# A change to a kernel

A Trainium2 kernel in raw Bass. Each change is traced through the code before it is run; then its result is given, and at the end why.

## The inputs

From the reference program:

~~~python
kernel_name = 'mk_conv_preact_d4_conv_nchw512_r2_dc5b54'
~~~

The reference program's inputs, by name, type and shape:

~~~text
x: float32 [32, 256, 28, 28]
L0_conv_gate_w: float32 [8, 256]
L0_conv_gate_b: float32 [8]
L0_conv_expert_w: float32 [8, 256, 256]
L1_conv_dw_w: float32 [256, 1, 3, 3]
L1_conv_dw_b: float32 [256]
L1_conv_bn1_g: float32 [256]
L1_conv_bn1_b: float32 [256]
L1_conv_bn1_m: float32 [256]
L1_conv_bn1_v: float32 [256]
L1_conv_pw_w: float32 [256, 256, 1, 1]
L1_conv_pw_b: float32 [256]
L1_conv_bn2_g: float32 [256]
L1_conv_bn2_b: float32 [256]
L1_conv_bn2_m: float32 [256]
L1_conv_bn2_v: float32 [256]
L2_conv_Wqkv: float32 [256, 768]
L2_conv_bqkv: float32 [768]
L2_conv_Wln: float32 [256, 256]
L2_conv_bln: float32 [256]
~~~

## The kernel

This version passes the check below. Parts that the changes do not touch are left out, as marked.

~~~python
from contextlib import ExitStack
import concourse.bass as bass
from concourse import mybir
ALU = mybir.AluOpType
ACT = mybir.ActivationFunctionType
F32 = mybir.dt.float32
F32R = mybir.dt.float32r
BF16 = mybir.dt.bfloat16
AX = mybir.AxisListType
P = 128
IMAGES = 32
C = 256
J = C // P
H = W = 28
HW = H * W
HALF = HW // 2
EXPERTS = 8
GROUP = C // 32
TAPS = 9
PH, PW = H + 2, W + 2
TOK = 112
M = HW // TOK
BOX_STEPS = 4
MIX_SLOTS = 4
UNROLL = 2
STAGES = 7
PARAMS = ["dw_b", "pw_b", "b_ln", "b_v", "bn1_g", "bn1_b", "bn1_m", "bn1_v", "bn2_g", "bn2_b", "bn2_m", "bn2_v"]
GN_EPS = 1e-5
BN_EPS = 1e-5
DW_THRESH = 4.0
PW_THRESH = 0.001
DIV_EPS = 1e-7
NORM_EPS = 1e-12
GN_SQ, GN_VAR, GN_R, GN_DONE = 1, 2, 3, 4
class Image:
    def __init__(self, pair, offset):
        self.pair, self.offset = pair, offset
    def __sub__(self, n):
        return Image(self.pair, self.offset - n)
    def __add__(self, n):
        return Image(self.pair, self.offset + n)
# ... lines 42 to 46 left out
    def odd(self):
        return self.offset % 2
    @property
    def active(self):
        return self.pair is not None or 0 <= self.offset < IMAGES
    @property
    def first(self):
        return self.pair is None and self.offset == 0
    @property
    def started(self):
        return self.pair is not None or self.offset >= 0
class Count:
    def __init__(self, sem, per=1):
        self.sem, self.per = sem, per
    def at(self, image, count=None):
        return image.times(self.per, self.per if count is None else count)
class DmaCount:
    def __init__(self, sems):
        self.sems = sems
    def of(self, image):
        return self.sems[image.odd]
    def at(self, image):
        turn = 16 * (image.offset // 2 + 1)
        return turn if image.pair is None else image.pair * 16 + turn
def build(nc, x, gate_wT, gate_b, expert_wT, dw_w, channel_params, pw_wT, w_qk, b_qk, w_vT, w_ln, group_mean, ident, out):
    with ExitStack() as ctx:
        def sb(name, shape, dt=F32):
            return ctx.enter_context(nc.sbuf_tensor(name, shape, dt))
        def sem(name):
            return ctx.enter_context(nc.semaphore(name))
        def sig(name, per=1):
            return Count(sem(name), per)
# ... lines 79 to 90 left out
        ones = sb("ones", [P, P])
# ... lines 92 to 108 left out
        x2 = sb("x2", [P, 2, J, HW])
        xn2 = sb("xn2", [P, J, HW])
        xn2_parts = sb("xn2_parts", [P, 2, J, HW], F32R)
        q2 = sb("q2", [TOK, M, C])
        k2 = sb("k2", [TOK, M, C])
        junk = sb("junk", [P, M * C], BF16)
        ksq = sb("ksq", [TOK, 2, C])
        ksum = sb("ksum", [TOK, 2, C])
        xT = sb("xT", [TOK, M, C])
        kx_parts = sb("kx_parts", [P, 2, J, C], F32R)
        attn_parts = sb("attn_parts", [P, 2, J, C], F32R)
        qT_parts = sb("qT_parts", [P, 2, J, HW], F32R)
        x3 = sb("x3", [P, 2, J, HW])
        x3pad = sb("x3pad", [P, J, PH, PW])
# ... lines 123 to 144 left out
        hmax = sb("hmax", [P, J])
        hmask = sb("hmask", [P, J])
        ymax = sb("ymax", [P, J])
        ymask = sb("ymask", [P, J])
        qk_sum = sb("qk_sum", [TOK, 2, M])
        qk_rec = sb("qk_rec", [TOK, 2, M])
        q_nsq = sb("q_nsq", [TOK, M])
        q_norm = sb("q_norm", [TOK, M])
        q_alpha = sb("q_alpha", [TOK, 3, M])
        k_norm = sb("k_norm", [P, J])
        k_inv = sb("k_inv", [P, 2, J])
        k_row = sb("k_row", [1, C])
        conv_ps = ctx.enter_context(nc.psum_tensor("conv_ps", [P, 4, 512], F32))
        tile_ps = ctx.enter_context(nc.psum_tensor("tile_ps", [P, 3, 512], F32))
        small_ps = ctx.enter_context(nc.psum_tensor("small_ps", [P, 512], F32))
        held = {name: sem(f"held_{name}") for name in ("dve", "pool", "sp")}
        def hold(eng, name):
            eng.sem_inc(held[name], 1)
        gate_loaded = sem("gate_loaded")
# ... lines 164 to 194 left out
        xn2_ready = sig("xn2_ready", J)
        xn2_hi = sig("xn2_hi", J)
        xn2_lo = sig("xn2_lo", J)
        qk_mm = sig("qk_mm", M)
        q2_ready = sig("q2_ready", M)
        k2_ready = sig("k2_ready", M)
        rec_step = sig("rec_step", 2)
        kn_ready = sig("kn_ready", M)
        q4_ready = sig("q4_ready", M)
        q_root = sig("q_root")
        alpha_step = sig("alpha_step", 3)
        qa_ready = sig("qa_ready", M)
        ksum_step = sig("ksum_step", 3 * M - 2)
        xT_mm = sig("xT_mm", 4)
        xT_ready = sig("xT_ready", 4)
        kx_mm = sig("kx_mm")
        kx_hi = sig("kx_hi")
        kx_lo = sig("kx_lo")
        ksum_mm = sig("ksum_mm")
        ksum_read = sig("ksum_read", 2)
        kinv_step = sig("kinv_step", 2)
        attn_w_mm = sig("attn_w_mm")
        attn_hi = sig("attn_hi", J)
        attn_lo = sig("attn_lo", J)
        qT_mm = sig("qT_mm", 4)
        qT_hi = sig("qT_hi", 4)
        qT_lo = sig("qT_lo", 4)
# ... lines 222 to 228 left out
        out_dram = out.rearrange("b (j p) h w -> b p j (h w)", p=P)
        def half(j):
            return slice(j * P, (j + 1) * P)
        def split(tile):
            return tile.rearrange("p (a n) -> p a n", a=2)
# ... lines 234 to 240 left out
        def conv_banks(j):
            return conv_ps[:, 2 * j:2 * j + 2, 0:HALF]
        def run(eng, step):
            first, last = 8, IMAGES - 2
            for t in range(-1, first):
                step(Image(None, t))
            with eng.Fori(first // UNROLL, last // UNROLL) as pair:
                for u in range(UNROLL):
                    step(Image(pair, u))
            for t in range(last, IMAGES + STAGES - 2):
                step(Image(None, t))
        PAIRS = [[2 * b, 2 * b + 1] if 2 * b + 1 < M else [2 * b] for b in range(4)]
        QUADS = [(j, ms) for j in range(J) for ms in ([0, 1, 2, 3], [4, 5, 6])]
        TAP_TURNS = [(0, 0)] + [turn for n in range(1, TAPS) for turn in ((0, n), (1, n - 1))] + [(1, TAPS - 1)]
# ... lines 255 to 270 left out
        GATE_LOADED, LOADED, EXPERTS_LOADED = 16 * len(gate_loads), 16 * len(loads), 16 * EXPERTS
        @block.sync
        def _(sp):
# ... lines 274 to 281 left out
            def step(t):
                Z, F = t + 1, t - 5
                if Z.active and (Z.pair is not None or Z.offset > 0):
                    if (Z - 2).active:
                        sp.wait_ge(x1_ready.sem, x1_ready.at(Z - 2))
                        hold(sp, "sp")
                    sp.dma_start(x0[:, Z.odd], x_dram[Z.times(1)]).then_inc(x_loaded.of(Z), 16)
                if F.active:
                    sp.wait_ge(x4_ready.sem, x4_ready.at(F))
                    sp.dma_start(out_dram[F.times(1)], x3[:, F.odd]).then_inc(stored.of(F), 16)
# ... lines 292 to 295 left out
        def _(pe):
            def setup():
                pe.wait_ge(w_loaded, LOADED)
                for i in range(J):
                    for d in range(J):
                        mm = nc.tensor.matmul(tile_ps[:, 0, i * C:(i + 1) * C], wvT_sb[:, d, half(i)],
                                              wln_sb[:, d, :], start=(d == 0), stop=(d == J - 1))
                mm.then_inc(setup_pe, 1)
                for o in range(J):
                    for d in range(J):
                        mm = nc.tensor.matmul(tile_ps[:, 1, o:o + 1], wln_sb[:, d, half(o)], bv_col[:, d:d + 1],
                                              start=(d == 0), stop=(d == J - 1))
                for d in range(J):
                    mm = nc.tensor.matmul(tile_ps[0:1, 2, 0:C], bv_col[:, d:d + 1], wln_sb[:, d, :],
                                          start=(d == 0), stop=(d == J - 1))
                mm.then_inc(setup_pe, 1)
            def setup_done():
                pe.wait_ge(setup_dve, SETUP_DVE)
                pe.wait_ge(bias_moved, 48)
            pe.wait_ge(gate_loaded, GATE_LOADED)
            pe.wait_ge(setup_pool, SETUP_POOL)
            def wait_free(*readers):
                for img, count, k in readers:
                    if img.active:
                        pe.wait_ge(count.sem, count.at(img, k))
                        return
            def group_means(Z, A, C_, E):
                if A.active:
                    pe.wait_ge(gate_step.sem, gate_step.at(A, 4))
                elif A.started:
                    pe.wait_ge(gn_read.sem, gn_read.at(A))
                if Z.active:
                    pe.wait_ge(gn_sums[0].sem, gn_sums[0].at(Z))
                for img, layer, made in ((A, 1, x1_ready), (C_, 2, x2_ready), (E, 3, x3_ready)):
                    if img.active:
                        pe.wait_ge(made.sem, made.at(img))
                        pe.wait_ge(gn_sums[layer].sem, gn_sums[layer].at(img))
                nc.tensor.matmul(small_ps[:, 0:16], gmean[:], gn_in[:].rearrange("p l n -> p (l n)"), start=True,
                                 stop=True).then_inc(gn_mm.sem, 1)
            def gate_logits(A):
                pe.wait_ge(gn_read.sem, gn_read.at(A))
                pe.wait_ge(gate_step.sem, gate_step.at(A, 3))
                for j in range(J):
                    mm = nc.tensor.matmul(small_ps[:, 0:EXPERTS], ones[:], gate_in[:, j, :], start=(j == 0),
                                          stop=(j == J - 1))
                mm.then_inc(gate_mm.sem, 1)
            def conv_tile(j, parts, first=True, last=True):
                for i, (wt, act) in enumerate(parts):
                    for a in range(2):
                        mm = nc.tensor.matmul(conv_ps[:, 2 * j + a, 0:HALF], wt[:, half(j)],
                                              act[:, a * HALF:(a + 1) * HALF],
                                              start=(first and i == 0), stop=(last and i == len(parts) - 1),
                                              skip_group_check=True)
                return mm
            def by_parts(wt, act):
                return [(wt[:, u, i, :], act[:, v, i, :]) for i in range(J) for u, v in ((0, 0), (0, 1), (1, 0))]
            def q_to_channels(E, banks):
                pe.wait_ge(qa_ready.sem, qa_ready.at(E))
                before = [[], [], [(E, kx_lo, 1)], [(E, qT_lo, 1)]]
                for n in banks:
                    j, ms = QUADS[n]
                    wait_free(*before[n])
                    for s, m in enumerate(ms):
                        mm = nc.tensor.transpose(tile_ps[:, QT_BANK[n], s * TOK:(s + 1) * TOK], q2[:, m, half(j)],
                                                 idn[0:TOK, 0:TOK])
                    mm.then_inc(qT_mm.sem, 1)
            def to_tokens(b, bank, source):
                for s, m in enumerate(PAIRS[b]):
                    for i in range(J):
                        mm = nc.tensor.transpose(tile_ps[0:TOK, bank, s * C + i * P:s * C + (i + 1) * P],
                                                 source[:, i, m * TOK:(m + 1) * TOK], idn[:])
                return mm
            def key_sums(E):
                wait_free((E, qT_lo, 2))
                pe.wait_ge(ksum_step.sem, ksum_step.at(E))
                bank = tile_ps[:, KSUM_BANK, :]
                nc.tensor.matmul(bank[0:1, 0:C], ones[0:TOK, 0:1], ksum[:, 0, :], start=True, stop=True)
                for c in range(J):
                    mm = nc.tensor.matmul(bank[:, C + c:C + c + 1], ksum[:, 1, half(c)], ones[0:TOK, 0:1],
                                          start=True, stop=True)
                mm.then_inc(ksum_mm.sem, 1)
            def attention_weights(E):
                wait_free((E, qT_lo, 3))
                pe.wait_ge(kx_lo.sem, kx_lo.at(E))
                pe.wait_ge(ksum_read.sem, ksum_read.at(E))
                for c in range(J):
                    dst = tile_ps[:, ATTN_BANK, c * C:(c + 1) * C]
                    nc.tensor.matmul(dst, k_row[:, half(c)], bv_ln[:], start=True, stop=False)
                    for i in range(J):
                        for u, v in ((0, 0), (0, 1), (1, 0)):
                            mm = nc.tensor.matmul(dst, kx_parts[:, u, i, half(c)], w_out[:, v, i, :], start=False,
                                                  stop=(i == J - 1 and u == 1))
                mm.then_inc(attn_w_mm.sem, 1)
            def value_out(B, D, E, F, j):
                wait_free((B, x1_ready, j + 1), (D, y_ready, j + 1), (F, x3_ready, j + 1))
                conv_tile(j, by_parts(w_out, xn2_parts), last=False).then_inc(value_mm.sem, 1)
            def attention_out(E, j):
                pe.wait_ge(attn_lo.sem, attn_lo.at(E))
                pe.wait_ge(qT_lo.sem, qT_lo.at(E))
                conv_tile(j, by_parts(attn_parts, qT_parts), first=False).then_inc(attn_mm.sem, 1)
            def pointwise(C_):
                pe.wait_ge(h_ready.sem, h_ready.at(C_))
                pe.wait_ge(pw_masked_ready.sem, pw_masked_ready.at(C_))
                for j in range(J):
                    wait_free((C_ - 2, x3_ready, j + 1), (C_ + 1, x1_ready, j + 1))
                    conv_tile(j, [(pw_masked[:, i, :], h[:, C_.odd, i, :]) for i in range(J)]).then_inc(pw_mm.sem, 1)
            def queries_keys(D):
                pe.wait_ge(xn2_lo.sem, xn2_lo.at(D))
                before = [[(D - 1, attn_lo, J)], [(D, xT_ready, 3)], [(D, xT_ready, 4)]
                          ] + [[(D, k2_ready, m - 2)] for m in range(3, M)]
                for m in range(M):
                    wait_free(*before[m])
                    bank = tile_ps[0:TOK, QK_BANK[m], :]
                    nc.tensor.matmul(bank, ones3[:], bqk3[:], start=True, stop=False)
                    for i in range(J):
                        for u, v in ((0, 0), (0, 1), (1, 0)):
                            mm = nc.tensor.matmul(bank, xn2_parts[:, u, i, m * TOK:(m + 1) * TOK], wqk[:, v, i, :],
                                                  start=False, stop=(i == J - 1 and u == 1))
                    mm.then_inc(qk_mm.sem, 1)
            def x2_to_tokens(D, E, banks):
                pe.wait_ge(xn2_ready.sem, xn2_ready.at(D))
                before = [[(E, qT_lo, 4)], [(E, ksum_read, 2)], [(D, xT_ready, 1)], [(D, xT_ready, 2)]]
                for b in banks:
                    wait_free(*before[b])
                    to_tokens(b, XT_BANK[b], xn2).then_inc(xT_mm.sem, 1)
            def mixed_conv(A):
                pe.wait_ge(xn0_ready.sem, xn0_ready.at(A))
                pe.wait_ge(mix_step.sem, mix_step.at(A))
                for j in range(J):
                    wait_free((A - 2, y_ready, j + 1), (A - 1, x1_ready, j + 1))
                    conv_tile(j, [(mixed[:, i * C:(i + 1) * C], xn0[:, i, :]) for i in range(J)]
                              ).then_inc(conv0_mm.sem, 1)
            def keys_x(D):
                pe.wait_ge(kn_ready.sem, kn_ready.at(D))
                pe.wait_ge(xT_ready.sem, xT_ready.at(D))
                for i in range(J):
                    for m in range(M):
                        mm = nc.tensor.matmul(tile_ps[:, KX_BANK, i * C:(i + 1) * C], xT[:, m, half(i)], k2[:, m, :],
                                              start=(m == 0), stop=(m == M - 1))
                mm.then_inc(kx_mm.sem, 1)
            def step(t):
                Z, A, B, C_, D, E, F = (t + 1 - n for n in range(STAGES))
                if E.active:
                    for j in range(J):
                        value_out(B, D, E, F, j)
                    q_to_channels(E, range(3))
                if A.active:
                    gate_logits(A)
                if t.first:
                    setup()
                if E.active:
                    q_to_channels(E, range(3, 4))
                    key_sums(E)
                if D.active:
                    x2_to_tokens(D, E, range(1))
                if E.active:
                    attention_weights(E)
                if D.active:
                    x2_to_tokens(D, E, range(1, 3))
                if E.active:
                    attention_out(E, 0)
                if D.active:
                    x2_to_tokens(D, E, range(3, 4))
                if E.active:
                    attention_out(E, 1)
                if D.active:
                    queries_keys(D)
                if C_.active:
                    pointwise(C_)
                if A.active:
                    mixed_conv(A)
                if t.first:
                    setup_done()
                if D.active:
                    keys_x(D)
                if t.pair is not None or t.offset < IMAGES + STAGES - 3:
                    group_means(Z, A, C_, E)
            run(pe, step)
        @block.vector
        def _(dve):
            setup = [0]
            def did(ins):
# ... lines 478 to 622 left out
            def box_sums(F, steps):
                for n in steps:
# ... lines 625 to 629 left out
                    dst, a, b = box_operands(0, n)
                    nc.vector.tensor_tensor(dst, a, b, ALU.add).then_inc(box_step[0].sem, 1)
            def make_x4(F):
                for j in range(J):
                    dve.wait_ge(box_step[j].sem, box_step[j].at(F))
                    x4 = x3[:, F.odd, j, :].rearrange("p (h w) -> p h w", w=W)
                    nc.vector.scalar_tensor_tensor(x4, x3pad[:, j, 1:1 + H, 1:1 + W], 1.0 / TAPS, x4, ALU.mult,
                                                   ALU.add).then_inc(x4_ready.sem, 1)
            def q_low(E):
                for n, (j, ms) in enumerate(QUADS):
                    cols = slice(ms[0] * TOK, (ms[-1] + 1) * TOK)
                    dve.wait_ge(qT_hi.sem, qT_hi.at(E, n + 1))
                    nc.vector.tensor_tensor(qT_parts[:, 1, j, cols], tile_ps[:, QT_BANK[n], 0:len(ms) * TOK],
                                            qT_parts[:, 0, j, cols].bitcast(F32), ALU.subtract).then_inc(qT_lo.sem, 1)
            def key_norms(E):
                dve.wait_ge(ksum_read.sem, ksum_read.at(E))
                nc.vector.tensor_scalar(k_inv[:, 0, :], k_norm[:], NORM_EPS, None, ALU.max).then_inc(kinv_step.sem, 1)
                dve.wait_ge(kinv_step.sem, kinv_step.at(E, 1))
                nc.vector.reciprocal(k_inv[:, 1, :], k_inv[:, 0, :]).then_inc(kinv_step.sem, 1)
            def attention_weights_low(E):
                dve.wait_ge(attn_hi.sem, attn_hi.at(E))
                for c in range(J):
                    nc.vector.scalar_tensor_tensor(attn_parts[:, 1, c, :], tile_ps[:, ATTN_BANK, c * C:(c + 1) * C],
                                                   k_inv[:, 1, c:c + 1], attn_parts[:, 0, c, :].bitcast(F32),
                                                   ALU.mult, ALU.subtract).then_inc(attn_lo.sem, 1)
            def x2_low(D):
                for j in range(J):
                    dve.wait_ge(xn2_hi.sem, xn2_hi.at(D, j + 1))
                    nc.vector.tensor_tensor(xn2_parts[:, 1, j, :], xn2[:, j, :], xn2_parts[:, 0, j, :].bitcast(F32),
                                            ALU.subtract).then_inc(xn2_lo.sem, 1)
            def reciprocal_sums(D):
                dve.wait_ge(k2_ready.sem, k2_ready.at(D))
                nc.vector.tensor_scalar(qk_rec[:], qk_sum[:], DIV_EPS, None, ALU.add).then_inc(rec_step.sem, 1)
                dve.wait_ge(rec_step.sem, rec_step.at(D, 1))
                nc.vector.reciprocal(qk_rec[:], qk_rec[:]).then_inc(rec_step.sem, 1)
            def q_scales(D):
                dve.wait_ge(q_root.sem, q_root.at(D))
                nc.vector.tensor_scalar(q_alpha[:, 0, :], q_norm[:], NORM_EPS, None, ALU.max).then_inc(alpha_step.sem, 1)
                dve.wait_ge(alpha_step.sem, alpha_step.at(D, 1))
                nc.vector.reciprocal(q_alpha[:, 1, :], q_alpha[:, 0, :]).then_inc(alpha_step.sem, 1)
                dve.wait_ge(alpha_step.sem, alpha_step.at(D, 2))
                nc.vector.scalar_tensor_tensor(q_alpha[:, 2, :], q_alpha[:, 1, :], float(HW) ** -0.5, qk_rec[:, 0, :],
                                               ALU.mult, ALU.mult).then_inc(alpha_step.sem, 1)
            def kx_low(E):
                dve.wait_ge(kx_hi.sem, kx_hi.at(E))
                nc.vector.tensor_tensor(kx_parts[:, 1], tile_ps[:, KX_BANK, :].rearrange("p (i c) -> p i c", i=J),
                                        kx_parts[:, 0].bitcast(F32), ALU.subtract).then_inc(kx_lo.sem, 1)
            def step(t):
                Z, A, B, C_, D, E, F = (t + 1 - n for n in range(STAGES))
# ... lines 679 to 732 left out
        def _(act):
            def setup():
                act.wait_ge(setup_dve, SETUP_BN)
                nc.scalar.activation(bn_shift[:], bn_tmp[:], ACT.Sqrt).then_inc(setup_act, 1)
                for k in range(3):
                    act.dma_start(bqk3[k:k + 1, :], bqk_parts[:, k, :]).then_inc(bias_moved, 16)
            act.wait_ge(setup_pool, SETUP_POOL)
            def junk_free(*writers):
                for img, count in writers:
                    if img.active:
                        act.wait_ge(count.sem, count.at(img))
                        return
            def deviations(A):
                act.wait_ge(gn.sem, gn.at(A, GN_VAR))
                nc.scalar.activation(gn_sd[:], gn_var[:], ACT.Sqrt).then_inc(gn_sqrt.sem, 1)
            def sum_squares(layer, img, source, ready):
                for j in range(J):
                    act.wait_ge(ready.sem, ready.at(img, j + 1))
                    nc.scalar.activation(junk[:, j * HW:(j + 1) * HW], source[:, j, :], ACT.Square,
                                         accum_out=gn_in[:, layer, 2 + j:3 + j]).then_inc(gn_sums[layer].sem, 1)
# ... lines 753 to 757 left out
            def normalise_x2(A, D):
                if (D - 1).active:
                    act.wait_ge(xT_mm.sem, xT_mm.at(D - 1))
                    act.wait_ge(xn2_lo.sem, xn2_lo.at(D - 1))
                normalise(A, 2, [xn2[:, j, :] for j in range(J)], [x2[:, D.odd, j, :] for j in range(J)], xn2_ready)
            def normalise_x3(A, F):
                if (F - 1).active:
                    act.wait_ge(x4_ready.sem, x4_ready.at(F - 1))
                normalise(A, 3, [x3pad[:, j, 1:1 + H, 1:1 + W] for j in range(J)],
                          [x3[:, F.odd, j, :].rearrange("p (h w) -> p h w", w=W) for j in range(J)], x3pad_ready)
            def normalise_x0(A, B):
                if B.active:
                    act.wait_ge(conv0_mm.sem, conv0_mm.at(B))
                normalise(A, 0, [xn0[:, j, :] for j in range(J)], [x0[:, A.odd, j, :] for j in range(J)], xn0_ready)
            def gated_experts(A):
# ... lines 773 to 776 left out
                for k in range(1 + MIX_SLOTS):
                    nc.scalar.activation(mixed[:] if k == 0 else mix_tmp[:, k - 1, :],
                                         expert_sb[:, k, :], ACT.Identity,
                                         scale=gate[:, k:k + 1]).then_inc(mix_mul.sem, 1)
            def x0_sum(Z, n):
                func, first = ((ACT.Square, 2), (ACT.Identity, 0))[n // J]
# ... lines 783 to 791 left out
            def q_high(E):
                if (E - 1).active:
                    act.wait_ge(attn_mm.sem, attn_mm.at(E - 1))
                for n, (j, ms) in enumerate(QUADS):
                    act.wait_ge(qT_mm.sem, qT_mm.at(E, n + 1))
                    nc.scalar.copy(qT_parts[:, 0, j, ms[0] * TOK:(ms[-1] + 1) * TOK],
                                   tile_ps[:, QT_BANK[n], 0:len(ms) * TOK]).then_inc(qT_hi.sem, 1)
            def copy_tokens(D, banks):
                if (D - 1).active:
                    act.wait_ge(kx_mm.sem, kx_mm.at(D - 1))
                for b in banks:
                    ms = PAIRS[b]
                    act.wait_ge(xT_mm.sem, xT_mm.at(D, b + 1))
                    nc.scalar.copy(xT[:, ms[0]:ms[-1] + 1, :],
                                   tile_ps[0:TOK, XT_BANK[b], 0:len(ms) * C].rearrange("p (m c) -> p m c", c=C)
                                   ).then_inc(xT_ready.sem, 1)
            def key_sums(E):
                act.wait_ge(ksum_mm.sem, ksum_mm.at(E))
                nc.scalar.copy(k_row[:], tile_ps[0:1, KSUM_BANK, 0:C]).then_inc(ksum_read.sem, 1)
                nc.scalar.activation(k_norm[:], tile_ps[:, KSUM_BANK, C:C + J], ACT.Sqrt).then_inc(ksum_read.sem, 1)
            def attention_weights_high(E):
                act.wait_ge(attn_w_mm.sem, attn_w_mm.at(E))
                act.wait_ge(kinv_step.sem, kinv_step.at(E))
                for c in range(J):
                    nc.scalar.activation(attn_parts[:, 0, c, :], tile_ps[:, ATTN_BANK, c * C:(c + 1) * C],
                                         ACT.Identity, scale=k_inv[:, 1, c:c + 1]).then_inc(attn_hi.sem, 1)
            def x2_high(D):
                act.wait_ge(xn2_ready.sem, xn2_ready.at(D))
                if (D - 1).active:
                    act.wait_ge(value_mm.sem, value_mm.at(D - 1))
                for j in range(J):
                    nc.scalar.copy(xn2_parts[:, 0, j, :], xn2[:, j, :]).then_inc(xn2_hi.sem, 1)
            def relu_h(B, j):
                act.wait_ge(dw_step[j].sem, dw_step[j].at(B))
                nc.scalar.activation(h[:, B.odd, j, :], h[:, B.odd, j, :], ACT.Relu, bias=bn_shift[:, 0, j:j + 1],
                                     scale=bn_scale[:, 0, j:j + 1]).then_inc(h_ready.sem, 1)
            def relu_y(C_, j):
                if (C_ - 2).active:
                    act.wait_ge(x3_ready.sem, x3_ready.at(C_ - 2))
                act.wait_ge(pw_mm.sem, pw_mm.at(C_, j + 1))
                nc.scalar.activation(split(x2[:, C_.odd, j, :]), conv_banks(j), ACT.Relu,
                                     bias=bn_shift[:, 1, j:j + 1],
                                     scale=bn_scale[:, 1, j:j + 1]).then_inc(y_ready.sem, 1)
            def square_qk(D, m):
                if m == 0 and (D - 1).active:
                    act.wait_ge(qT_mm.sem, qT_mm.at(D - 1))
                    act.wait_ge(kx_mm.sem, kx_mm.at(D - 1))
                    act.wait_ge(ksum_step.sem, ksum_step.at(D - 1))
                act.wait_ge(qk_mm.sem, qk_mm.at(D, m + 1))
                bank = tile_ps[0:TOK, QK_BANK[m], :]
                nc.scalar.activation(q2[:, m, :], bank[:, 0:C], ACT.Square,
                                     accum_out=qk_sum[:, 0, m:m + 1]).then_inc(q2_ready.sem, 1)
                nc.scalar.activation(k2[:, m, :], bank[:, C:2 * C], ACT.Square,
                                     accum_out=qk_sum[:, 1, m:m + 1]).then_inc(k2_ready.sem, 1)
            def q_norms(D):
                act.wait_ge(rec_step.sem, rec_step.at(D))
                for m in range(M):
                    nc.scalar.activation(junk[0:TOK, m * C:(m + 1) * C], q2[:, m, :], ACT.Square,
                                         scale=qk_rec[:, 0, m:m + 1],
                                         accum_out=q_nsq[:, m:m + 1]).then_inc(q4_ready.sem, 1)
                act.wait_ge(q4_ready.sem, q4_ready.at(D))
                nc.scalar.activation(q_norm[:], q_nsq[:], ACT.Sqrt).then_inc(q_root.sem, 1)
            def scale_q(D):
                act.wait_ge(alpha_step.sem, alpha_step.at(D))
                for m in range(M):
                    nc.scalar.activation(q2[:, m, :], q2[:, m, :], ACT.Identity,
                                         scale=q_alpha[:, 2, m:m + 1]).then_inc(qa_ready.sem, 1)
            def kx_high(E):
                act.wait_ge(kx_mm.sem, kx_mm.at(E))
                if (E - 1).active:
                    act.wait_ge(attn_w_mm.sem, attn_w_mm.at(E - 1))
                nc.scalar.copy(kx_parts[:, 0], tile_ps[:, KX_BANK, :].rearrange("p (i c) -> p i c", i=J)
                               ).then_inc(kx_hi.sem, 1)
            def step(t):
                Z, A, B, C_, D, E, F = (t + 1 - n for n in range(STAGES))
                if A.started:
                    deviations(A)
                if E.active:
                    kx_high(E)
                if D.active:
                    normalise_x2(A, D)
                if E.active:
                    q_high(E)
                    key_sums(E)
                if D.active:
                    copy_tokens(D, range(1))
                if F.active:
                    normalise_x3(A, F)
                if E.active:
                    attention_weights_high(E)
                if D.active:
                    copy_tokens(D, range(1, 3))
                    x2_high(D)
                if C_.active:
                    relu_h(C_, 1)
                if D.active:
                    copy_tokens(D, range(3, 4))
                if A.active:
                    normalise_x0(A, B)
                if A.active:
                    gated_experts(A)
                if t.first:
                    setup()
                for m in range(M):
                    if D.active:
                        square_qk(D, m)
                    if Z.active and 0 < m <= 2 * J:
                        x0_sum(Z, m - 1)
                if E.active:
                    junk_free((Z, gn_sums[0]))
                    sum_squares(3, E, x3[:, E.odd], x3_ready)
                if C_.active:
                    relu_y(C_, 0)
                if C_.active:
                    relu_y(C_, 1)
                if D.active:
                    junk_free((E, gn_sums[3]), (Z, gn_sums[0]))
                    q_norms(D)
                if C_.active:
                    junk_free((D, q4_ready), (E, gn_sums[3]), (Z, gn_sums[0]))
                    sum_squares(2, C_, x2[:, C_.odd], x2_ready)
                if t.first:
                    act.wait_ge(setup_dve, SETUP_DVE)
                if A.active:
                    junk_free((C_, gn_sums[2]), (Z, gn_sums[0]))
                    sum_squares(1, A, x1[:, A.odd], x1_ready)
                if D.active:
                    scale_q(D)
                if B.active:
                    relu_h(B, 0)
            run(act, step)
        @block.gpsimd
        def _(pool):
            nc.gpsimd.memset(ones[:], 1.0).then_inc(setup_pool, 1)
            nc.gpsimd.memset(ones3[:], 1.0).then_inc(setup_pool, 1)
            nc.gpsimd.memset(xpad[:], 0.0).then_inc(setup_pool, 1)
            nc.gpsimd.memset(x3pad[:], 0.0).then_inc(setup_pool, 1)
            nc.gpsimd.memset(row_sums[:], 0.0).then_inc(setup_pool, 1)
            nc.gpsimd.memset(gn_in[:], 0.0).then_inc(setup_pool, 1)
            def normalise_x1(A, B, C_):
                pool.wait_ge(setup_pool, SETUP_POOL)
                pool.wait_ge(gn.sem, gn.at(A))
                if C_.active:
                    for count in dw_step:
                        pool.wait_ge(count.sem, count.at(C_))
                hold(pool, "pool")
                for j in range(J):
                    nc.gpsimd.tensor_scalar(xpad[:, j, 1:1 + H, 1:1 + W],
                                            x1[:, B.odd, j, :].rearrange("p (h w) -> p h w", w=W),
                                            gn_r[:, 1, j:j + 1], gn_s[:, 1, j:j + 1], ALU.mult,
                                            ALU.add).then_inc(xpad_ready.sem, 1)
            def box_sums(F):
                pool.wait_ge(x3pad_ready.sem, x3pad_ready.at(F))
                for n in range(BOX_STEPS):
                    if n:
                        pool.wait_ge(box_step[1].sem, box_step[1].at(F, n))
                    nc.gpsimd.tensor_tensor(*box_operands(1, n), ALU.add).then_inc(box_step[1].sem, 1)
            def mask_weights(C_):
                if (C_ - 1).active:
                    pool.wait_ge(pw_mm.sem, pw_mm.at(C_ - 1))
                pool.wait_ge(w_loaded, LOADED)
                pool.wait_ge(hmask_step.sem, hmask_step.at(C_))
                hold(pool, "pool")
                for j in range(J):
                    nc.gpsimd.tensor_scalar(pw_masked[:, j, :], pw_sb[:, j, :], hmask[:, j:j + 1], 0.0, ALU.mult,
                                            ALU.add).then_inc(pw_masked_ready.sem, 1)
            def mix(A):
                for k in range(1, EXPERTS):
                    slot = mix_tmp[:, (k - 1) % MIX_SLOTS, :]
                    rest = k - MIX_SLOTS
                    if rest > 0:
                        pool.wait_ge(mix_step.sem, mix_step.at(A, rest))
                        hold(pool, "pool")
                        nc.gpsimd.tensor_scalar(slot, expert_sb[:, k, :], gate[:, k:k + 1], 0.0, ALU.mult,
                                                ALU.add).then_inc(mix_mul_rest.sem, 1)
                        pool.wait_ge(mix_mul_rest.sem, mix_mul_rest.at(A, rest))
                    else:
                        pool.wait_ge(mix_mul.sem, mix_mul.at(A, k + 1))
                    if k > 1:
                        pool.wait_ge(mix_step.sem, mix_step.at(A, k - 1))
                    nc.gpsimd.tensor_tensor(mixed[:], mixed[:], slot, ALU.add).then_inc(mix_step.sem, 1)
            def scale_k(D):
                pool.wait_ge(rec_step.sem, rec_step.at(D))
                hold(pool, "pool")
                for m in range(M):
                    nc.gpsimd.tensor_scalar(k2[:, m, :], k2[:, m, :], qk_rec[:, 1, m:m + 1], 0.0, ALU.mult,
                                            ALU.add).then_inc(kn_ready.sem, 1)
            def sum_k(D):
                if (D - 1).active:
                    pool.wait_ge(ksum_mm.sem, ksum_mm.at(D - 1))
                done = 0
                for m in range(M):
                    pool.wait_ge(kn_ready.sem, kn_ready.at(D, m + 1))
                    if m == 0:
                        nc.gpsimd.tensor_tensor(ksum[:, 1, :], k2[:, 0, :], k2[:, 0, :], ALU.mult).then_inc(
                            ksum_step.sem, 1)
                        done += 1
                        continue
                    if m >= 3:
                        pool.wait_ge(ksum_step.sem, ksum_step.at(D, 3 * (m - 2) + 1))
                    nc.gpsimd.tensor_tensor(ksq[:, m % 2, :], k2[:, m, :], k2[:, m, :], ALU.mult).then_inc(
                        ksum_step.sem, 1)
                    a = k2[:, 0, :] if m == 1 else ksum[:, 0, :]
                    nc.gpsimd.tensor_tensor(ksum[:, 0, :], a, k2[:, m, :], ALU.add).then_inc(ksum_step.sem, 1)
                    done += 2
                    pool.wait_ge(ksum_step.sem, ksum_step.at(D, done))
                    nc.gpsimd.tensor_tensor(ksum[:, 1, :], ksum[:, 1, :], ksq[:, m % 2, :], ALU.add).then_inc(
                        ksum_step.sem, 1)
                    done += 1
            def step(t):
                Z, A, B, C_, D, E, F = (t + 1 - n for n in range(STAGES))
                if B.active:
                    normalise_x1(A, B, C_)
                if F.active:
                    box_sums(F)
                if C_.active:
                    mask_weights(C_)
                if A.active:
                    mix(A)
                if D.active:
                    scale_k(D)
                    sum_k(D)
            run(pool, step)
SETUP_PARTS = 12 + 6 + 5
SETUP_BN = SETUP_PARTS + 2
SETUP_DVE = SETUP_BN + 10 + 2 + 2 + 2
SETUP_POOL = 6
QT_BANK, KSUM_BANK, ATTN_BANK = [0, 1, 2, 0], 1, 2
XT_BANK, QK_BANK, KX_BANK = [0, 1, 0, 1], [(m + 2) % 3 for m in range(M)], 2
def kernel(x, L0_conv_gate_w, L0_conv_gate_b, L0_conv_expert_w, L1_conv_dw_w, L1_conv_dw_b, L1_conv_bn1_g,
           L1_conv_bn1_b, L1_conv_bn1_m, L1_conv_bn1_v, L1_conv_pw_w, L1_conv_pw_b, L1_conv_bn2_g, L1_conv_bn2_b,
           L1_conv_bn2_m, L1_conv_bn2_v, L2_conv_Wqkv, L2_conv_bqkv, L2_conv_Wln, L2_conv_bln):
    import numpy as np
    import concourse.bacc as bacc
    from concourse.bass_utils import run_bass_kernel_spmd
    c = np.arange(P)
    group_mean = ((c[:, None] // GROUP) == (c[None, :] // GROUP)).astype(np.float32) / (GROUP * HW)
    per_channel = {
        "dw_b": L1_conv_dw_b, "pw_b": L1_conv_pw_b, "b_ln": L2_conv_bln, "b_v": np.asarray(L2_conv_bqkv)[2 * C:],
        "bn1_g": L1_conv_bn1_g, "bn1_b": L1_conv_bn1_b, "bn1_m": L1_conv_bn1_m, "bn1_v": L1_conv_bn1_v,
        "bn2_g": L1_conv_bn2_g, "bn2_b": L1_conv_bn2_b, "bn2_m": L1_conv_bn2_m, "bn2_v": L1_conv_bn2_v,
    }
    arrays = {
        "x": x,
        "gate_wT": np.asarray(L0_conv_gate_w).T,
        "gate_b": L0_conv_gate_b,
        "expert_wT": np.asarray(L0_conv_expert_w).transpose(0, 2, 1),
        "dw_w": L1_conv_dw_w,
        "channel_params": np.stack([np.asarray(per_channel[name]).reshape(J, P) for name in PARAMS]).transpose(2, 0, 1),
        "pw_wT": np.asarray(L1_conv_pw_w)[:, :, 0, 0].T,
        "w_qk": np.asarray(L2_conv_Wqkv)[:, :2 * C],
        "b_qk": np.asarray(L2_conv_bqkv)[:2 * C],
        "w_vT": np.asarray(L2_conv_Wqkv)[:, 2 * C:].T,
        "w_ln": L2_conv_Wln,
        "group_mean": group_mean,
        "ident": np.eye(P, dtype=np.float32),
    }
    arrays = {name: np.ascontiguousarray(a) for name, a in arrays.items()}
    nc = bacc.Bacc("TRN2", target_bir_lowering=False, num_devices=1)
    t = {name: nc.dram_tensor(name, a.shape, mybir.dt.from_np(a.dtype), kind="ExternalInput").ap()
         for name, a in arrays.items()}
    out = nc.dram_tensor("out", (IMAGES, C, H, W), F32, kind="ExternalOutput").ap()
    build(nc, out=out, **t)
    r = run_bass_kernel_spmd(nc, [arrays], core_ids=[0])
    return r.results[0]["out"]
~~~

## The check

Each version is built for the chip and then run in the instruction-level simulator with its race detector on. The run must end, and the outputs must be finite and agree with the reference within bounds. A version can fail by a data race, a semaphore race, a deadlock, NaN or inf, wrong values, a read of memory that it has not written, or a refusal by the build. The simulator fills memory that was never written with NaN and refuses most reads of bytes that still belong to an earlier tile.

## Change 1, to the kernel above

~~~diff
--- before.py
+++ after.py
@@ -112,8 +112,7 @@
         q2 = sb("q2", [TOK, M, C])
         k2 = sb("k2", [TOK, M, C])
         junk = sb("junk", [P, M * C], BF16)
-        ksq = sb("ksq", [TOK, 2, C])
-        ksum = sb("ksum", [TOK, 2, C])
+        k4 = sb("k4", [TOK, M, C])
         xT = sb("xT", [TOK, M, C])
         kx_parts = sb("kx_parts", [P, 2, J, C], F32R)
         attn_parts = sb("attn_parts", [P, 2, J, C], F32R)
@@ -148,6 +147,8 @@
         ymask = sb("ymask", [P, J])
         qk_sum = sb("qk_sum", [TOK, 2, M])
         qk_rec = sb("qk_rec", [TOK, 2, M])
+        qk_sums = sb("qk_sums", [TOK, 2, M])
+        k_rec2 = sb("k_rec2", [TOK, M])
         q_nsq = sb("q_nsq", [TOK, M])
         q_norm = sb("q_norm", [TOK, M])
         q_alpha = sb("q_alpha", [TOK, 3, M])
@@ -198,15 +199,14 @@
         qk_mm = sig("qk_mm", M)
         q2_ready = sig("q2_ready", M)
         k2_ready = sig("k2_ready", M)
-        rec_step = sig("rec_step", 2)
-        kn_ready = sig("kn_ready", M)
+        rec_step = sig("rec_step", 3)
+        k4_ready = sig("k4_ready")
         q4_ready = sig("q4_ready", M)
         q_root = sig("q_root")
         alpha_step = sig("alpha_step", 3)
         qa_ready = sig("qa_ready", M)
-        ksum_step = sig("ksum_step", 3 * M - 2)
         xT_mm = sig("xT_mm", 4)
-        xT_ready = sig("xT_ready", 4)
+        xT_ready = sig("xT_ready", M)
         kx_mm = sig("kx_mm")
         kx_hi = sig("kx_hi")
         kx_lo = sig("kx_lo")
@@ -351,7 +351,7 @@
                 return [(wt[:, u, i, :], act[:, v, i, :]) for i in range(J) for u, v in ((0, 0), (0, 1), (1, 0))]
             def q_to_channels(E, banks):
                 pe.wait_ge(qa_ready.sem, qa_ready.at(E))
-                before = [[], [], [(E, kx_lo, 1)], [(E, qT_lo, 1)]]
+                before = [[], [(E, ksum_read, 2)], [(E, kx_lo, 1)], [(E, qT_lo, 1)]]
                 for n in banks:
                     j, ms = QUADS[n]
                     wait_free(*before[n])
@@ -365,14 +365,17 @@
                         mm = nc.tensor.transpose(tile_ps[0:TOK, bank, s * C + i * P:s * C + (i + 1) * P],
                                                  source[:, i, m * TOK:(m + 1) * TOK], idn[:])
                 return mm
-            def key_sums(E):
-                wait_free((E, qT_lo, 2))
-                pe.wait_ge(ksum_step.sem, ksum_step.at(E))
+            def key_sums(D):
+                wait_free((D, xT_ready, 4))
+                pe.wait_ge(k4_ready.sem, k4_ready.at(D))
                 bank = tile_ps[:, KSUM_BANK, :]
-                nc.tensor.matmul(bank[0:1, 0:C], ones[0:TOK, 0:1], ksum[:, 0, :], start=True, stop=True)
+                for m in range(M):
+                    nc.tensor.matmul(bank[0:1, 0:C], qk_rec[:, 1, m:m + 1], k2[:, m, :], start=(m == 0),
+                                     stop=(m == M - 1), skip_group_check=True)
                 for c in range(J):
-                    mm = nc.tensor.matmul(bank[:, C + c:C + c + 1], ksum[:, 1, half(c)], ones[0:TOK, 0:1],
-                                          start=True, stop=True)
+                    for m in range(M):
+                        mm = nc.tensor.matmul(bank[:, C + c:C + c + 1], k4[:, m, half(c)], k_rec2[:, m:m + 1],
+                                              start=False, stop=(m == M - 1), skip_group_check=True)
                 mm.then_inc(ksum_mm.sem, 1)
             def attention_weights(E):
                 wait_free((E, qT_lo, 3))
@@ -401,7 +404,7 @@
                     conv_tile(j, [(pw_masked[:, i, :], h[:, C_.odd, i, :]) for i in range(J)]).then_inc(pw_mm.sem, 1)
             def queries_keys(D):
                 pe.wait_ge(xn2_lo.sem, xn2_lo.at(D))
-                before = [[(D - 1, attn_lo, J)], [(D, xT_ready, 3)], [(D, xT_ready, 4)]
+                before = [[(D - 1, attn_lo, J)], [(D - 1, qT_lo, 4)], [(D - 1, qT_lo, 2)]
                           ] + [[(D, k2_ready, m - 2)] for m in range(3, M)]
                 for m in range(M):
                     wait_free(*before[m])
@@ -412,9 +415,9 @@
                             mm = nc.tensor.matmul(bank, xn2_parts[:, u, i, m * TOK:(m + 1) * TOK], wqk[:, v, i, :],
                                                   start=False, stop=(i == J - 1 and u == 1))
                     mm.then_inc(qk_mm.sem, 1)
-            def x2_to_tokens(D, E, banks):
+            def x2_to_tokens(D, banks):
                 pe.wait_ge(xn2_ready.sem, xn2_ready.at(D))
-                before = [[(E, qT_lo, 4)], [(E, ksum_read, 2)], [(D, xT_ready, 1)], [(D, xT_ready, 2)]]
+                before = [[(D, k2_ready, 5)], [(D, k2_ready, 6)], [(D, k2_ready, 7)], [(D, xT_ready, 2)]]
                 for b in banks:
                     wait_free(*before[b])
                     to_tokens(b, XT_BANK[b], xn2).then_inc(xT_mm.sem, 1)
@@ -426,10 +429,11 @@
                     conv_tile(j, [(mixed[:, i * C:(i + 1) * C], xn0[:, i, :]) for i in range(J)]
                               ).then_inc(conv0_mm.sem, 1)
             def keys_x(D):
-                pe.wait_ge(kn_ready.sem, kn_ready.at(D))
-                pe.wait_ge(xT_ready.sem, xT_ready.at(D))
+                pe.wait_ge(k2_ready.sem, k2_ready.at(D))
                 for i in range(J):
                     for m in range(M):
+                        if i == 0 and m in (0, M - 1):
+                            pe.wait_ge(xT_ready.sem, xT_ready.at(D, M if m else M - 1))
                         mm = nc.tensor.matmul(tile_ps[:, KX_BANK, i * C:(i + 1) * C], xT[:, m, half(i)], k2[:, m, :],
                                               start=(m == 0), stop=(m == M - 1))
                 mm.then_inc(kx_mm.sem, 1)
@@ -445,29 +449,24 @@
                     setup()
                 if E.active:
                     q_to_channels(E, range(3, 4))
-                    key_sums(E)
-                if D.active:
-                    x2_to_tokens(D, E, range(1))
-                if E.active:
                     attention_weights(E)
-                if D.active:
-                    x2_to_tokens(D, E, range(1, 3))
                 if E.active:
                     attention_out(E, 0)
-                if D.active:
-                    x2_to_tokens(D, E, range(3, 4))
-                if E.active:
                     attention_out(E, 1)
                 if D.active:
                     queries_keys(D)
                 if C_.active:
                     pointwise(C_)
+                if D.active:
+                    x2_to_tokens(D, range(3))
                 if A.active:
                     mixed_conv(A)
                 if t.first:
                     setup_done()
                 if D.active:
+                    x2_to_tokens(D, range(3, 4))
                     keys_x(D)
+                    key_sums(D)
                 if t.pair is not None or t.offset < IMAGES + STAGES - 3:
                     group_means(Z, A, C_, E)
             run(pe, step)
@@ -659,9 +658,13 @@
                                             ALU.subtract).then_inc(xn2_lo.sem, 1)
             def reciprocal_sums(D):
                 dve.wait_ge(k2_ready.sem, k2_ready.at(D))
-                nc.vector.tensor_scalar(qk_rec[:], qk_sum[:], DIV_EPS, None, ALU.add).then_inc(rec_step.sem, 1)
+                nc.vector.tensor_scalar(qk_sums[:], qk_sum[:], DIV_EPS, None, ALU.add).then_inc(rec_step.sem, 1)
                 dve.wait_ge(rec_step.sem, rec_step.at(D, 1))
-                nc.vector.reciprocal(qk_rec[:], qk_rec[:]).then_inc(rec_step.sem, 1)
+                if (D - 1).active:
+                    dve.wait_ge(ksum_mm.sem, ksum_mm.at(D - 1))
+                nc.vector.reciprocal(qk_rec[:], qk_sums[:]).then_inc(rec_step.sem, 1)
+                dve.wait_ge(rec_step.sem, rec_step.at(D, 2))
+                nc.vector.tensor_tensor(k_rec2[:], qk_rec[:, 1, :], qk_rec[:, 1, :], ALU.mult).then_inc(rec_step.sem, 1)
             def q_scales(D):
                 dve.wait_ge(q_root.sem, q_root.at(D))
                 nc.vector.tensor_scalar(q_alpha[:, 0, :], q_norm[:], NORM_EPS, None, ALU.max).then_inc(alpha_step.sem, 1)
@@ -796,15 +799,17 @@
                     act.wait_ge(qT_mm.sem, qT_mm.at(E, n + 1))
                     nc.scalar.copy(qT_parts[:, 0, j, ms[0] * TOK:(ms[-1] + 1) * TOK],
                                    tile_ps[:, QT_BANK[n], 0:len(ms) * TOK]).then_inc(qT_hi.sem, 1)
-            def copy_tokens(D, banks):
+            def copy_tokens(D, tiles):
                 if (D - 1).active:
                     act.wait_ge(kx_mm.sem, kx_mm.at(D - 1))
-                for b in banks:
-                    ms = PAIRS[b]
-                    act.wait_ge(xT_mm.sem, xT_mm.at(D, b + 1))
-                    nc.scalar.copy(xT[:, ms[0]:ms[-1] + 1, :],
-                                   tile_ps[0:TOK, XT_BANK[b], 0:len(ms) * C].rearrange("p (m c) -> p m c", c=C)
-                                   ).then_inc(xT_ready.sem, 1)
+                act.wait_ge(rec_step.sem, rec_step.at(D, 2))
+                for m in tiles:
+                    act.wait_ge(xT_mm.sem, xT_mm.at(D, m // 2 + 1))
+                    nc.scalar.activation(xT[:, m, :], tile_ps[0:TOK, XT_BANK[m // 2], m % 2 * C:(m % 2 + 1) * C], ACT.Identity,
+                                         scale=qk_rec[:, 1, m:m + 1]).then_inc(xT_ready.sem, 1)
+            def fourth_powers(D):
+                act.wait_ge(k2_ready.sem, k2_ready.at(D))
+                nc.scalar.activation(k4[:], k2[:], ACT.Square).then_inc(k4_ready.sem, 1)
             def key_sums(E):
                 act.wait_ge(ksum_mm.sem, ksum_mm.at(E))
                 nc.scalar.copy(k_row[:], tile_ps[0:1, KSUM_BANK, 0:C]).then_inc(ksum_read.sem, 1)
@@ -836,7 +841,7 @@
                 if m == 0 and (D - 1).active:
                     act.wait_ge(qT_mm.sem, qT_mm.at(D - 1))
                     act.wait_ge(kx_mm.sem, kx_mm.at(D - 1))
-                    act.wait_ge(ksum_step.sem, ksum_step.at(D - 1))
+                    act.wait_ge(ksum_mm.sem, ksum_mm.at(D - 1))
                 act.wait_ge(qk_mm.sem, qk_mm.at(D, m + 1))
                 bank = tile_ps[0:TOK, QK_BANK[m], :]
                 nc.scalar.activation(q2[:, m, :], bank[:, 0:C], ACT.Square,
@@ -867,25 +872,20 @@
                 if A.started:
                     deviations(A)
                 if E.active:
+                    key_sums(E)
                     kx_high(E)
                 if D.active:
                     normalise_x2(A, D)
                 if E.active:
                     q_high(E)
-                    key_sums(E)
-                if D.active:
-                    copy_tokens(D, range(1))
                 if F.active:
                     normalise_x3(A, F)
                 if E.active:
                     attention_weights_high(E)
                 if D.active:
-                    copy_tokens(D, range(1, 3))
                     x2_high(D)
                 if C_.active:
                     relu_h(C_, 1)
-                if D.active:
-                    copy_tokens(D, range(3, 4))
                 if A.active:
                     normalise_x0(A, B)
                 if A.active:
@@ -900,10 +900,14 @@
                 if E.active:
                     junk_free((Z, gn_sums[0]))
                     sum_squares(3, E, x3[:, E.odd], x3_ready)
+                if D.active:
+                    fourth_powers(D)
                 if C_.active:
                     relu_y(C_, 0)
                 if C_.active:
                     relu_y(C_, 1)
+                if D.active:
+                    copy_tokens(D, range(M))
                 if D.active:
                     junk_free((E, gn_sums[3]), (Z, gn_sums[0]))
                     q_norms(D)
@@ -970,34 +974,6 @@
                     if k > 1:
                         pool.wait_ge(mix_step.sem, mix_step.at(A, k - 1))
                     nc.gpsimd.tensor_tensor(mixed[:], mixed[:], slot, ALU.add).then_inc(mix_step.sem, 1)
-            def scale_k(D):
-                pool.wait_ge(rec_step.sem, rec_step.at(D))
-                hold(pool, "pool")
-                for m in range(M):
-                    nc.gpsimd.tensor_scalar(k2[:, m, :], k2[:, m, :], qk_rec[:, 1, m:m + 1], 0.0, ALU.mult,
-                                            ALU.add).then_inc(kn_ready.sem, 1)
-            def sum_k(D):
-                if (D - 1).active:
-                    pool.wait_ge(ksum_mm.sem, ksum_mm.at(D - 1))
-                done = 0
-                for m in range(M):
-                    pool.wait_ge(kn_ready.sem, kn_ready.at(D, m + 1))
-                    if m == 0:
-                        nc.gpsimd.tensor_tensor(ksum[:, 1, :], k2[:, 0, :], k2[:, 0, :], ALU.mult).then_inc(
-                            ksum_step.sem, 1)
-                        done += 1
-                        continue
-                    if m >= 3:
-                        pool.wait_ge(ksum_step.sem, ksum_step.at(D, 3 * (m - 2) + 1))
-                    nc.gpsimd.tensor_tensor(ksq[:, m % 2, :], k2[:, m, :], k2[:, m, :], ALU.mult).then_inc(
-                        ksum_step.sem, 1)
-                    a = k2[:, 0, :] if m == 1 else ksum[:, 0, :]
-                    nc.gpsimd.tensor_tensor(ksum[:, 0, :], a, k2[:, m, :], ALU.add).then_inc(ksum_step.sem, 1)
-                    done += 2
-                    pool.wait_ge(ksum_step.sem, ksum_step.at(D, done))
-                    nc.gpsimd.tensor_tensor(ksum[:, 1, :], ksum[:, 1, :], ksq[:, m % 2, :], ALU.add).then_inc(
-                        ksum_step.sem, 1)
-                    done += 1
             def step(t):
                 Z, A, B, C_, D, E, F = (t + 1 - n for n in range(STAGES))
                 if B.active:
@@ -1008,16 +984,13 @@
                     mask_weights(C_)
                 if A.active:
                     mix(A)
-                if D.active:
-                    scale_k(D)
-                    sum_k(D)
             run(pool, step)
 SETUP_PARTS = 12 + 6 + 5
 SETUP_BN = SETUP_PARTS + 2
 SETUP_DVE = SETUP_BN + 10 + 2 + 2 + 2
 SETUP_POOL = 6
 QT_BANK, KSUM_BANK, ATTN_BANK = [0, 1, 2, 0], 1, 2
-XT_BANK, QK_BANK, KX_BANK = [0, 1, 0, 1], [(m + 2) % 3 for m in range(M)], 2
+XT_BANK, QK_BANK, KX_BANK = [0, 1, 2, 0], [(m + 2) % 3 for m in range(M)], 2
 def kernel(x, L0_conv_gate_w, L0_conv_gate_b, L0_conv_expert_w, L1_conv_dw_w, L1_conv_dw_b, L1_conv_bn1_g,
            L1_conv_bn1_b, L1_conv_bn1_m, L1_conv_bn1_v, L1_conv_pw_w, L1_conv_pw_b, L1_conv_bn2_g, L1_conv_bn2_b,
            L1_conv_bn2_m, L1_conv_bn2_v, L2_conv_Wqkv, L2_conv_bqkv, L2_conv_Wln, L2_conv_bln):
~~~

### Trace

1. The hunks in order:
   - Buffers: `ksq`/`ksum` go; `k4` [112, 7, 256], `qk_sums` [112, 2, 7] and `k_rec2` [112, 7] come.
   - Semaphores: `rec_step` goes from 2 to 3 per image, `xT_ready` from 4 to 7, `k4_ready` is new; `kn_ready` and `ksum_step` go.
   - PE: `q_to_channels` bank 1 waits `ksum_read`. `key_sums` takes D, with `start=False` column groups in bank 1. `queries_keys` and `x2_to_tokens` get new `before` lists. `keys_x` waits in two parts. `step` is reordered; `XT_BANK` is [0, 1, 2, 0].
   - DVE: `reciprocal_sums` gets three instructions, the last writing `k_rec2`.
   - ACT: `copy_tokens` scales per tile, `fourth_powers` is new, `key_sums(E)` moves to the front.
   - Pool: `scale_k` and `sum_k` go.

2. Arithmetic. The old code normalised k2 by rec and summed. The new one uses Σ rec·k2 for the row, Σ k4·rec² for the columns, and Σ (x·rec)·k2 for KX. These are the same sums. Contractions run over 112 partitions on both operands, and outputs are [1, 256], [128, 1] and [128, 256], all legal.

3. Accumulation bits in bank 1. Does the column group, with `start=False` from m=0, find clear bits?
   - The row matmul writes partition 0 only, so its start clears quadrant 0 only. Quadrants 1-3 at columns 256 and 257 depend on the previous writer.
   - That writer is `to_tokens` b=1: four fp32 transposes to 112 partitions, at columns 0, 128, 256 and 384.
   - If each carries first_mm, the last one (384:512) clears the whole bank on all four quadrants (112 rounds up to 128) and sets only 384:512.
   - Columns 256 and 257 are then clear, m=0 overwrites, and m=1..6 add.
   - The Trainium skill describes packed transposes as all carrying first_mm. The builder's flag is not printed, so a little doubt stays.

4. Bank 0 reuse. QK m=1 and m=4 use bank 0 (`QK_BANK` = [2, 0, 1, 2, 0, 1, 2]). m=1 waits qT_lo 4, the last reader of the n=3 transposes. xT b=0 waits k2_ready 5, which is m=4. b=3 waits xT_ready 2, the tiles of b=0. The next step's n=0 follows `keys_x`, which waited xT_ready 7. Ordered.

5. Banks 1 and 2. QK m=2 waits qT_lo 2 (n=1). xT b=1 waits k2_ready 6 (m=5). `key_sums` waits xT_ready 4 (tiles 2 and 3). qT n=1 waits ksum_read 2. In bank 2, m=0 waits attn_lo, b=2 waits k2_ready 7, KX waits xT_ready 6 (tiles 4 and 5), qT n=2 waits kx_lo, and attention waits qT_lo 3. All covered.

6. Removed waits and buffer reuse.
   - k2 and k4 rewrites: `square_qk` m=0 waits kx_mm and ksum_mm of D-1, and `fourth_powers` follows it on ACT.
   - xT rewrite: kx_mm(D-1).
   - qk_rec and k_rec2 rewrites: ksum_mm(D-1), taken before the reciprocal.
   - k_row is now rewritten without the attn_mm(E-1) wait in front. ACT waits ksum_mm(E), which PE issues after `attention_weights(E-1)` in the previous step; matmuls complete in program order, so that read is over.

7. Deadlock. ACT `key_sums(E)` needs only the previous PE step. `copy_tokens` comes after both `relu_y` calls and needs xT b=0..3, issued after `pointwise`, and rec_step 2, which needs k2_ready 7. PE `mixed_conv` needs `y_ready`, produced before `copy_tokens`. b=3 needs xT_ready 2, which needs only b=0. No cycle appears in the printed lines. The DVE `step` is left out.

8. New names: who orders each first read on PE in `key_sums(D)`?
   - k4: `pe.wait_ge(k4_ready.sem, k4_ready.at(D))`. Closed.
   - k2: k2_ready in `keys_x`. Closed.
   - qk_rec: PE waits xT_ready, and ACT waited `rec_step.at(D, 2)`, the reciprocal. Closed through ACT.
   - k_rec2: the writer is DVE's third instruction, `tensor_tensor(k_rec2[:], ...)`, which makes rec_step 3. Is 3 awaited by anyone before PE reads `k_rec2[:, m:m + 1]`?

9. Running the counts for image 0 (D=0): rec_step goes 1 after add, 2 after reciprocal, 3 after the square. ACT `copy_tokens` passes at 2 and emits xT_ready 1..7. PE passes xT_ready 6, 7 and 4, and k4_ready 1, which comes from ACT's `fourth_powers` waiting on k2_ready only. It then issues the column matmuls. None of these carries rec_step 3. For image n the value is 3n+2, with the same gap.

10. Could another wait carry it? The only printed wait for the full count is in ACT `q_norms`: `rec_step.at(D)`. It comes after `copy_tokens` on ACT, and its results (q4_ready, q_root, qa_ready) reach PE only after `key_sums(D)`. `mixed_conv` waits on mix_step (Pool) and y_ready (ACT). `group_means` comes after `key_sums`.

11. An indirect DVE edge: `pointwise` waits `x3_ready` of E, and pw_masked_ready, which needs `hmask_step`. If the unseen DVE step placed those producers after `reciprocal_sums(D)`, the edge would exist.
    - At D=0, E is inactive, so the x3 route is gone. At D=31, C_ and A are inactive, so `pointwise` and the mask route are gone.
    - One of the routes would have to lie behind `reciprocal_sums`. Neither producer needs image D's keys, and no printed line puts them there.

12. Does time close it? The square normally ends long before the 14 KX matmuls and 7 row matmuls finish. Yet PE and DVE run independently and order only through semaphores, so this is luck of timing rather than an ordering. An SBUF write and read of k_rec2 stay unordered.

13. Weighing. Banks, the reuse of k2/k4/xT/qk_rec, and the progress order hold. The bit state of bank 1 rests on the transposes' start flag, a smaller doubt. The leading fault is k_rec2: written at rec_step 3, read by PE after a chain that carries only 2. A race detector is expected to report that pair at the first image reaching `key_sums`. The forecast is a data race.

Verdict before the run: it fails with a data race (chance of passing: 14 in 100).

### Result

The version failed with a data race.

~~~text
RaceCondition: Single-core race (core 0)
READ(k_rec2) without proper synchronization with prior op WRITE(k_rec2) which is DVE instruction #182, but this READ is only synchronized with DVE instructions through #181.
Prior Instruction I-3605 : DVE TensorTensor wait:S[rec_step]>=2 out=[dt.float32@k_rec2_set:[[7, 112], [1, 7]]] in=[dt.float32@qk_rec_set+7:[[14, 112], [1, 7]], dt.float32@qk_rec_set+7:[[14, 112], [1, 7]]] op=AluOpType.mult  update:S[rec_step]++1
Current Instruction I-392 :  PE Matmult out=[dt.float32@tile_ps_set+768:[[1536, 128], [1, 1]]] in=[dt.float32@k_rec2_set:[[7, 112], [1, 1]], dt.float32@k4_set:[[1792, 112], [1, 128]]] start_tensor_calc=False stop_tensor_calc=False tile_size=(128, 128) tile_position=(0, 0) 
~~~

## Trying a fix

Steps 8 and 9 found this fault: `DVE #182` is the `k_rec2` `TensorTensor`, and the PE `Matmult` reading it is ordered only through #181, the reciprocal. `key_sums(D)` must itself wait for the third `rec_step`, because `copy_tokens` carries only the second.

~~~diff
--- before.py
+++ after.py
@@ -369,4 +369,5 @@
                 wait_free((D, xT_ready, 4))
                 pe.wait_ge(k4_ready.sem, k4_ready.at(D))
+                pe.wait_ge(rec_step.sem, rec_step.at(D))
                 bank = tile_ps[:, KSUM_BANK, :]
                 for m in range(M):
~~~

The new wait asks for 3n+3 at image n, the increment carried by the write of `k_rec2`, so every column matmul follows it. That write needs only the reciprocal before it, which waits for the previous image's `ksum_mm`, so no cycle appears. ACT already waits for the same count in `q_norms`. What remains is the bit state of bank 1 under `start=False`, which could show as wrong values; the printed bank order argues for clear bits. Chance of passing: 84 in 100.

The patched version passed the check.

The pass confirms that the wait for the third `rec_step` orders the read of `k_rec2`, and that the `start=False` sums agree with the reference in the simulator; the patched version was not run on a chip. The patch cures the fault and keeps the whole change. It stands ahead of the row matmuls, which read only `qk_rec` and `k2`, so it gives up their overlap with the multiply. Placed between the row matmuls and the column matmuls, the same wait would order the read of `k_rec2` and keep that overlap (not run).

## Why change 1 failed

The deciding rule is in the Trainium skill's architecture page: engines run in parallel and synchronise only through semaphores.

Before the change, `key_sums` waited `ksum_step.at(E)`, the full count of the Pool instructions that made its `ksum` operands. The change removed that wait and put none for the full `rec_step` in its place.

On a chip PE could read a stale or unwritten `k_rec2`. The multiply probably finishes first in practice, but nothing guarantees it (not run).

The trace in hindsight. Steps 8 and 9 decided it, and they hold.

Step 11 rested partly on the left-out DVE `step` and is incomplete: at D=0 `pointwise` also waits `x1_ready` of B through `(C_ + 1, x1_ready, j + 1)`, and `h_ready`. The result settles that no such unseen route orders this read.

The doubt of step 3, about cleared bits with `start=False`, is settled for the simulator: the patched version keeps that flag and its values agree with the reference.

To carry over. When a change gives a semaphore an extra increment for a new buffer, check that each reader's chain of waits carries that increment's count; here the chain through `xT_ready` carried only the count before it.
